# Two-layer gated causal attention with split-bfloat16 scores and an FP4 MLP

A Trainium2 kernel in raw Bass, and a series of changes to it. Each change is traced through the code, then its result is given.

The kernel normalizes 8 sequences of 512 tokens, prepares queries, keys and values, and runs attention twice, with a second preparation and an FP4 MLP between the two. Prepared queries and keys go to DRAM as split bfloat16 parts in `q_img` and `k_img`, and `load_qk` brings them back into `qm` and `kh`, one chunk of two pairs at a time. In `attention` the tensor engine fills score tiles once for the row maxima (`fill_a`) and once for the exponentials (`fill_b`); the vector engine reduces, the scalar engine does the exponentials and evacuations, gpsimd splits the maxima and copies values, and the sync engine issues the loads. Semaphores named per layer order the engines, and `sequences` emits a first turn, a loop body and a last turn. At startup `qm`, the ones rows of `kh`, `vh` and `ps_o` are filled by memsets, which the waits on `filled_in`, `q_zeroed` and `nparts_step` order before later use.

## The inputs

The reference program's inputs, by name, type and shape:

~~~text
L0_attn_x: float32 [8, 512, 128]
L0_attn_wq: float32 [128, 128]
L0_attn_bq: float32 [128]
L0_attn_wk: float32 [128, 128]
L0_attn_bk: float32 [128]
L0_attn_wv: float32 [128, 128]
L0_attn_bv: float32 [128]
L0_attn_wo: float32 [128, 128]
L0_attn_bo: float32 [128]
L0_attn_pw1: float32 [3, 64, 128]
L0_attn_pb1: float32 [3, 64]
L0_attn_pw2: float32 [3, 16, 64]
L0_attn_pb2: float32 [3, 16]
L0_attn_sw1: float32 [64, 128]
L0_attn_sb1: float32 [64]
L0_attn_sw2: float32 [3, 64]
L0_attn_sb2: float32 [3]
L0_ffn_W_r: float32 [128, 128]
L0_ffn_W_k: float32 [128, 128]
L0_ffn_W_v: float32 [128, 128]
L0_ffn_mu_r: float32 [128]
L0_ffn_mu_k: float32 [128]
L1_attn_wq: float32 [128, 32]
L1_attn_bq: float32 [32]
L1_attn_wqc: float32 [32, 0]
L1_attn_bqc: float32 [0]
L1_attn_wqr: float32 [128, 128]
L1_attn_bqr: float32 [128]
L1_attn_wkv: float32 [128, 32]
L1_attn_bkv: float32 [32]
L1_attn_wkr: float32 [128, 128]
L1_attn_bkr: float32 [128]
L1_attn_wkc: float32 [32, 0]
L1_attn_bkc: float32 [0]
L1_attn_wv: float32 [32, 128]
L1_attn_bv: float32 [128]
L1_attn_wo: float32 [128, 128]
L1_attn_bo: float32 [128]
L1_ffn_w_gate: float32 [352, 128]
L1_ffn_w_up: float32 [352, 128]
L1_ffn_w_down: float32 [128, 352]
~~~

## The kernel

This version passes the check below. Parts that the changes do not touch are left out, as marked.

~~~python
from contextlib import ExitStack
import numpy as np
import concourse.bass as bass
from concourse import mybir
F32 = mybir.dt.float32
BF16 = mybir.dt.bfloat16
I32 = mybir.dt.int32
ALU = mybir.AluOpType
ACT = mybir.ActivationFunctionType
AX = mybir.AxisListType
P = 128
NB = 8
T = 512
TT = T // P
D = 128
H = 16
HD = D // H
VW = HD + 1
PAIRS = H // 2
QKR = 6 * HD
SR = QKR + 3
UNITS = 6
UW = (4, 4, 2)
HC = P * sum(UW)
CH = 4
LEAD = 4
INNER = 352
WQ = 6 * D + INNER
QB = 16
MASKED = -1e9
BIG = 1e30
EPS = 1e-5
ROUND = 1.5 * 2.0 ** 22
# ... lines 34 to 39 left out
        self.n += 1
    def settle(self):
        self.eng.wait_ge(self.sem, self.base + self.n)
    def at(self, base):
        self.base, self.n = base, 0
def bc(ap, axis, n):
    a = ap.unsqueeze(axis)
    shape = list(a.shape)
    shape[axis] = n
    return a.broadcast_to(shape)
def sequences(eng, turn):
    turn(0, first=True, last=False)
    with eng.Fori(1, NB - 1) as n:
        turn(n, first=False, last=False)
    turn(NB - 1, first=False, last=True)
def build(nc, a, out):
    ctx = ExitStack()
    def sb(name, shape, dt=F32):
        return ctx.enter_context(nc.sbuf_tensor(name, shape, dt))
    def sem(name):
        return ctx.enter_context(nc.semaphore(name))
    with ctx:
        x = sb("x", [P, NB * TT, D])
        mean = sb("mean", [P, NB * TT])
        rstd = sb("rstd", [P, NB * TT])
        ident = sb("ident", [P, P])
        tri = sb("tri", [P, 3, P])
        identb = sb("identb", [P, P], BF16)
        maskq = sb("maskq", [P, 2, P], BF16)
        maskk = sb("maskk", [P, 2, P], BF16)
        ones = sb("ones", [P, P])
# ... lines 71 to 82 left out
        q_img = nc.dram_tensor("q_img", [NB, PAIRS, 2 * QKR, T], BF16).ap()
        k_img = nc.dram_tensor("k_img", [NB, PAIRS, 2 * QKR, T], BF16).ap()
        with nc.Block() as blk:
            cs = sem("const_step")
            @blk.sync
            def _(sp):
                for b in range(NB):
                    sp.dma_start(x[:, TT * b:TT * b + TT, :],
                                 a["x"][b].rearrange("(t p) d -> p t d", p=P)).then_inc(x_in, 16)
                sp.dma_start(w1[:, :, :], a["w1"]).then_inc(const_in, 16)
                sp.wait_ge(const_in, 7 * 16)
                sp.wait_ge(x_in, NB * 16)
            @blk.scalar
            def _(act):
                act.dma_start(nlater[:, :], a["nlater"]).then_inc(const_in, 16)
                act.dma_start(ident[:, :], a["ident"]).then_inc(const_in, 16)
                act.dma_start(tri[:, :, :], a["tri"]).then_inc(const_in, 16)
                act.dma_start(colb[:, :], a["colb"]).then_inc(const_in, 16)
                act.dma_start(rowb[:, :, :], a["rowb"].partition_broadcast(P)).then_inc(const_in, 16)
                act.dma_start(w0[:, :, :], a["w0"]).then_inc(const_in, 16)
            @blk.vector
            def _(dve):
                nc.vector.memset(ones[:, :], 1.0).then_inc(cs, 1)
                dve.wait_ge(const_in, 7 * 16)
                nc.vector.tensor_copy(identb[:, :], ident[:, :]).then_inc(cs, 1)
                for m, k in ((maskq, 0), (maskk, 1)):
                    nc.vector.tensor_copy(m[:, :, :], bc(tri[:, k, :], 1, 2)).then_inc(cs, 1)
        layer_norm_stats(nc, sem, sb, 0, x, mean, rstd)
        head_gates(nc, sem, a, x, mean, rstd, ones, ident, colb, gpos, qscale, qbias)
        prepare_layer0(nc, sem, x, mean, rstd, ones, ident, tri, rowb, colb, w0, qscale, qbias,
                       v_all, later, q_img, k_img)
        attention(nc, sem, 0, x, ident, identb, maskq, maskk, w0[:, 3, :], gpos, nlater, v_all, later,
                  q_img, k_img, ones)
        layer_norm_stats(nc, sem, sb, 1, x, mean, rstd)
        prepare_layer1(nc, sem, a, x, mean, rstd, ones, ident, rowb, colb, w1, v_all, q_img, k_img)
        fp4_mlp(nc, sem, a, x, mean, rstd, ident, rowb)
        attention(nc, sem, 1, x, ident, identb, maskq, maskk, w1[:, 4, :], gpos, nlater, v_all, later,
                  q_img, k_img, ones)
        with nc.Block() as blk:
            @blk.sync
            def _(sp):
                stored = sem("stored")
                for b in range(NB):
                    sp.dma_start(out[b].rearrange("(t p) d -> p t d", p=P),
                                 x[:, TT * b:TT * b + TT, :]).then_inc(stored, 16)
                sp.wait_ge(stored, NB * 16)
def layer_norm_stats(nc, sem, sb, layer, x, mean, rstd):
    with ExitStack() as c:
        half = c.enter_context(nc.sbuf_tensor(f"half{layer}", [P, NB * TT, 6], F32))
        var = c.enter_context(nc.sbuf_tensor(f"var{layer}", [P, NB * TT], F32))
        tmp = c.enter_context(nc.sbuf_tensor(f"lntmp{layer}", [P, NB * TT], F32))
        ln_step, var_ready, sqrt_ready = sem(f"ln_step{layer}"), sem(f"var_ready{layer}"), sem(f"sqrt_ready{layer}")
        with nc.Block() as blk:
            @blk.vector
            def _(dve):
# ... lines 138 to 153 left out
                dve.wait_ge(sqrt_ready, 1)
                nc.vector.reciprocal(rstd[:, :], tmp[:, :]).then_inc(ln_step, 1)
            @blk.scalar
            def _(act):
                act.wait_ge(var_ready, 1)
                nc.scalar.activation(tmp[:, :], var[:, :], ACT.Sqrt).then_inc(sqrt_ready, 1)
def normalize(nc, line, n, xn, x, mean, rstd):
    m = mean[:, bass.ds(n * TT, TT)].unsqueeze(2).broadcast_to([P, TT, D])
    r = rstd[:, bass.ds(n * TT, TT)].unsqueeze(2).broadcast_to([P, TT, D])
# ... lines 163 to 165 left out
def head_gates(nc, sem, a, x, mean, rstd, ones, ident, colb, gpos, qscale, qbias):
    DH = D // 2
    NP = 3
    NL = NP + NP * H
    with ExitStack() as c:
        def sb(name, shape):
            return c.enter_context(nc.sbuf_tensor(name, shape, F32))
# ... lines 173 to 180 left out
        ps_m = c.enter_context(nc.psum_tensor("ps_m", [P, 512], F32))
        ps_h = c.enter_context(nc.psum_tensor("ps_h", [P, 512], F32))
        ps_l = c.enter_context(nc.psum_tensor("ps_l", [P, 512], F32))
        ps_g = c.enter_context(nc.psum_tensor("ps_g", [P, 512], F32))
        ps_b = c.enter_context(nc.psum_tensor("ps_b", [P, 512], F32))
# ... lines 186 to 191 left out
            def _(sp):
                sp.dma_start(g1[:, :, :], a["g1"]).then_inc(gate_in, 16)
                sp.dma_start(g1b[:, :], a["g1b"]).then_inc(gate_in, 16)
                sp.dma_start(g2[:, :], a["g2"]).then_inc(gate_in, 16)
                sp.dma_start(g2b[:, :], a["g2b"].partition_broadcast(NB)).then_inc(gate_in, 16)
                sp.dma_start(onehot[:, :, :], a["onehot"]).then_inc(gate_in, 16)
                sp.wait_ge(gate_in, 5 * 16)
# ... lines 199 to 266 left out
            def _(act):
                act.wait_ge(gate_in, 5 * 16)
                act.wait_ge(hid_pre, 1)
                for p in range(1 + NP):
                    nc.scalar.activation(hid[:, p, :], ps_h[0:DH, p * NB:p * NB + NB], ACT.Gelu, bias=g1b[:, p:p + 1]).then_inc(hid_ready, 1)
                act.wait_ge(lg_ready, 1)
                nc.scalar.activation(lg[:, :], lg[:, :], ACT.Exp).then_inc(exp_ready, 1)
# ... lines 274 to 281 left out
Q_PARTS = (0, 0, 0, 1, 1, 2)
K_PARTS = (0, 1, 2, 0, 1, 0)
# ... lines 284 to 287 left out
STORED = 16 * 6
def prepare_layer0(nc, sem, x, mean, rstd, ones, ident, tri, rowb, colb, w0, qscale, qbias, v_all, later, q_img, k_img):
    with ExitStack() as c:
        def sb(name, shape, dt=F32):
            return c.enter_context(nc.sbuf_tensor("c_" + name, shape, dt))
        def bank(name):
            return c.enter_context(nc.psum_tensor("c_" + name, [P, 512], F32))
# ... lines 295 to 310 left out
        with nc.Block() as blk:
            @blk.vector
            def _(dve):
# ... lines 314 to 324 left out
                def turn(n, first, last):
# ... lines 326 to 337 left out
                    nc.vector.tensor_tensor(v_all[:, bass.ds(n, 1), :].rearrange("p a (t d) -> p (a t) d", t=TT),
                                            ps_v[:, :].rearrange("p (t d) -> p t d", t=TT), bc(rowb[:, 0, :], 1, TT), ALU.add).then_inc(s["v_ready"], 1)
                    if not last:
                        normalized(n + 1)
# ... lines 342 to 354 left out
            def _(act):
                act.wait_ge(s["init"], 2)
                def copy_xt(n, first=False):
                    act.wait_ge(s["xn_read"], n + 1)
                    if not first:
# ... lines 360 to 363 left out
                def turn(n, first, last):
                    act.wait_ge(s["xt_ready"], n + 1)
                    nc.scalar.activation(shift[:, :], xt[:, 1:T + 1], ACT.Identity, scale=colb[:, 2:3]).then_inc(s["shifted"], 1)
                    nc.scalar.activation(shift2[:, :], xt[:, 1:T + 1], ACT.Identity, scale=colb[:, 3:4]).then_inc(s["shifted"], 1)
                    act.wait_ge(s["k_mm"], n + 1)
                    if not first:
                        act.wait_ge(s["k_split"], n)
                    nc.scalar.activation(kf[:, :], ps_k[:, :], ACT.Identity, bias=colb[:, 1:2]).then_inc(s["k_ready"], 1)
                    act.wait_ge(s["q_ready"], n + 1)
                    if not first:
# ... lines 374 to 383 left out
                    act.wait_ge(s["l_mm"], n + 1)
                    nc.scalar.activation(later[:, bass.ds(n, 1), :].rearrange("p a c -> p (a c)"), ps_l[:, :], ACT.Identity).then_inc(s["l_read"], 1)
                    act.wait_ge(s["r_mm"], n + 1)
                    if not first:
# ... lines 388 to 390 left out
            @blk.gpsimd
            def _(pool):
                def turn(n, first, last):
                    pool.wait_ge(s["q_round"], 2 * n + 1)
                    nc.gpsimd.tensor_tensor(qrest[:, :], qf[:, :], qp[:, 0, :], ALU.subtract).then_inc(s["q_rest"], 1)
                    pool.wait_ge(s["kr_ready"], n + 1)
                    if not first:
                        pool.wait_ge(s["f_mm"], n)
                    nc.gpsimd.tensor_tensor(ka[:, :], kr[:, :], kr[:, :], ALU.mult).then_inc(s["ka_ready"], 1)
                    pool.wait_ge(s["q_round"], 2 * n + 2)
                    nc.gpsimd.tensor_tensor(qp[:, 2, :], qrest[:, :], qp[:, 1, :], ALU.subtract).then_inc(s["q_split"], 1)
                    pool.wait_ge(s["mix_ready"], n + 1)
                    if not first:
                        pool.wait_ge(s["x_done"], n)
                    mt = mixb[:, :].rearrange("p (t d) -> p t d", t=TT)
                    nc.gpsimd.tensor_tensor(mt, mix[:, :].rearrange("p (t d) -> p t d", t=TT), bc(rowb[:, 1, :], 1, TT), ALU.add).then_inc(s["mix_read"], 1)
                    pool.wait_ge(s["mix_read"], n + 1)
                    nc.gpsimd.tensor_tensor(x[:, bass.ds(n * TT, TT), :], x[:, bass.ds(n * TT, TT), :], mt, ALU.add).then_inc(s["x_done"], 1)
                sequences(pool, turn)
            @blk.sync
            def _(sp):
                def turn(n, first, last):
                    sp.wait_ge(s["q_split"], n + 1)
                    store_parts(sp, q_img, n, qp, Q_PARTS, s["q_stored"])
                    sp.wait_ge(s["k_split"], n + 1)
                    store_parts(sp, k_img, n, kp, K_PARTS, s["k_stored"])
                sequences(sp, turn)
                sp.wait_ge(s["q_stored"], NB * STORED)
                sp.wait_ge(s["k_stored"], NB * STORED)
            @blk.tensor
            def _(pe):
                def transpose_xn(n, first=False):
                    pe.wait_ge(s["xn_ready"], n + 1)
                    if not first:
# ... lines 425 to 429 left out
                def turn(n, first, last):
                    pe.wait_ge(s["xt_ready"], n + 1)
                    if not first:
                        pe.wait_ge(s["q_ready"], n)
                    nc.tensor.matmul(ps_q[:, :], w0[:, 0, :], xt[:, 1:T + 1], start=True, stop=True).then_inc(s["q_mm"], 1)
                    if not first:
                        pe.wait_ge(s["k_ready"], n)
                    nc.tensor.matmul(ps_k[:, :], w0[:, 1, :], xt[:, 1:T + 1], start=True, stop=True).then_inc(s["k_mm"], 1)
                    if not first:
                        pe.wait_ge(s["v_ready"], n)
# ... lines 440 to 443 left out
                    if not first:
                        pe.wait_ge(s["kr_ready"], n)
                    nc.tensor.matmul(ps_c[:, :], w0[:, 5, :], xk[:, :], start=True, stop=True).then_inc(s["c_mm"], 1)
                    if not first:
                        pe.wait_ge(s["r_ready"], n)
# ... lines 449 to 469 left out
def attention(nc, sem, layer, x, ident, identb, maskq, maskk, wo, gpos, nlater, v_all, later, q_img, k_img, ones):
    L = f"a{layer}_"
    QUADS = CH
    with ExitStack() as c:
        def sb(name, shape, dt=F32):
            return c.enter_context(nc.sbuf_tensor(L + name, shape, dt))
# ... lines 476 to 480 left out
        nrest = sb("nrest", [P, TT, 4])
        nparts = sb("nparts", [P, TT, 2, 3, 2], BF16)
        nrows = sb("nrows", [12, T], BF16)
        marg = sb("marg", [P, CH, TT, 4])
        mexp = sb("mexp", [P, CH, TT, 4])
        outt = sb("outt", [P, T])
        share, total = sb("share", [P, TT, 4, VW]), sb("total", [P, TT, 4, VW])
        rec = sb("rec", [P, 2, TT, 4])
        heads = sb("heads", [P, TT, D])
        headst = sb("headst", [P, T])
        ps_a = c.enter_context(nc.psum_tensor(L + "ps_a", [P, 2, T], F32))
        ps_b = c.enter_context(nc.psum_tensor(L + "ps_b", [P, 2, T], F32))
        ps_o = c.enter_context(nc.psum_tensor(L + "ps_o", [P, 2, T], F32))
        ps_n = c.enter_context(nc.psum_tensor(L + "ps_n", [P, 2 * T], BF16))
        ps_w = c.enter_context(nc.psum_tensor(L + "ps_w", [P, T], F32))
        names = ("filled_in q_zeroed a_filled a_reduced max_step nmax_ready nparts_step nparts_ready nparts_read marg_ready "
                 "mexp_ready nrows_ready nrows_in b_filled b_exped v_ready pv_done outt_ready outt_read post_step "
                 "outputs_ready heads_read headst_ready wo_done x_added").split()
        s = {k: sem(L + k) for k in names}
        qk_in = [sem(f"{L}qk_in{i}") for i in range(CH)]
        STEPS_MAX = 4 if layer == 0 else 0
        STEPS_POST = 4 if layer == 0 else 1
        def zero(n, k=0):
            return isinstance(n, int) and n == 0 and k <= 0
        with nc.Block() as blk:
            @blk.tensor
            def _(pe):
                def score_unit(ps, parts, diag, mask, filled):
                    for stationary, moving, at in parts:
                        nc.tensor.matmul(ps[:, at:at + moving.shape[-1]], stationary, moving, start=(at == 0), stop=False, skip_group_check=True)
                    nc.tensor.matmul(diag, identb[:, :], mask, start=False, stop=True, skip_group_check=True).then_inc(filled, 1)
                def fill_a(n, g, u):
                    unit = (PAIRS * n + g) * UNITS + u
                    if u == 0 and g % 2 == 0:
                        pe.wait_ge(qk_in[g // 2], (n + 1) * 48)
                    if not zero(n, g * UNITS + u - 1):
                        pe.wait_ge(s["a_reduced"], unit - 1)
                    ps, h = ps_a[:, u % 2, :], 2 * g + u // 3
                    def tile(i, at):
                        return qm[0:2 * QKR, h, i * P:i * P + P], kh[0:2 * QKR, g, 0:(i + 1) * P], at
                    parts, diag, mask = (([tile(3, 0)], ps[:, 3 * P:T], maskq[:, 0, :]),
                                         ([tile(2, 0), tile(0, 3 * P)], ps[:, 2 * P:T], maskq[:, :, :].rearrange("p a b -> p (a b)")),
                                         ([tile(1, 0)], ps[:, P:2 * P], maskq[:, 0, :]))[u % 3]
                    score_unit(ps, parts, diag, mask, s["a_filled"])
                def fill_b(n, g, u):
                    unit = (PAIRS * n + g) * UNITS + u
                    if u == 0 and g % 2 == 0:
                        pe.wait_ge(s["nrows_in"], (CH * n + g // 2 + 1) * 32)
                    if not zero(n, g * UNITS + u - 1):
                        pe.wait_ge(s["b_exped"], unit - 1)
# ... lines 531 to 537 left out
                def column(j):
                    return (0, T, 2 * T, T + 3 * P)[j]
# ... lines 540 to 552 left out
                def transpose_max(n, ch):
                    pe.wait_ge(s["nparts_ready"], CH * n + ch + 1)
                    if not zero(n, ch):
                        pe.wait_ge(s["nrows_ready"], CH * n + ch)
                    for i in range(TT):
                        last = nc.tensor.transpose(ps_n[0:12, i * P:i * P + P], nparts[:, i, :, :, :].rearrange("p a s g -> p (a s g)"), identb[:, :])
                    last.then_inc(s["nparts_read"], 1)
                def transpose_quad(n, q):
                    pe.wait_ge(s["outt_ready"], QUADS * n + q + 1)
                    if q > 0:
                        pe.wait_ge(s["outputs_ready"], QUADS * n + q)
                    elif not zero(n):
                        pe.wait_ge(s["x_added"], n)
                    for t in range(TT):
                        last = nc.tensor.transpose(ps_w[:, t * P:t * P + P], outt[:, t * P:t * P + P], ident[:, :])
                    last.then_inc(s["outt_read"], 1)
                def transpose_heads(n):
                    pe.wait_ge(s["outputs_ready"], QUADS * (n + 1))
                    for t in range(TT):
                        last = nc.tensor.transpose(ps_w[:, t * P:t * P + P], heads[:, t, :], ident[:, :])
                    last.then_inc(s["heads_read"], 1)
                def project_out(n):
                    pe.wait_ge(s["headst_ready"], n + 1)
                    for t in range(TT):
                        last = nc.tensor.matmul(ps_w[:, t * P:t * P + P], headst[:, t * P:t * P + P], wo, start=True, stop=True)
                    last.then_inc(s["wo_done"], 1)
                pe.wait_ge(s["filled_in"], 2)
                for g in range(LEAD):
                    for u in range(UNITS):
                        fill_a(0, g, u)
                transpose_max(0, 0)
                def before(n, g):
                    return (n, (g - 2) // 2) if g >= 2 else (n - 1, QUADS - 1)
                def turn(n, first, last):
                    for g in range(PAIRS):
                        for u in range(UNITS):
                            ga = g + LEAD
                            if not (last and ga >= PAIRS):
                                fill_a(n if ga < PAIRS else n + 1, ga % PAIRS, u)
                            fill_b(n, g, u)
                            if u == 4 and g % 2 == 0 and not (last and g == PAIRS - 2):
                                ch = (g + 2) // 2
                                transpose_max(n if ch < CH else n + 1, ch % CH)
                            if u in (0, 3) and not (first and g < 2):
                                pv(*before(n, g), 2 * (g % 2) + u // 3)
                            if u == 5 and g % 2 == 0 and not (first and g < 4):
                                if g >= 4:
                                    transpose_quad(n, g // 2 - 2)
                                else:
                                    transpose_quad(n - 1, g // 2 + 2)
                            if g == 3 and not first and u == 4:
                                transpose_heads(n - 1)
                            if g == 4 and not first and u == 1:
                                project_out(n - 1)
                sequences(pe, turn)
                transpose_quad(NB - 1, 2)
                for j in range(TT):
                    pv(NB - 1, 3, j)
                transpose_quad(NB - 1, 3)
                transpose_heads(NB - 1)
                project_out(NB - 1)
            @blk.vector
            def _(dve):
                for ch in range(CH):
                    nc.vector.memset(qm[:, 4 * ch:4 * ch + 4, :], 0.0).then_inc(s["q_zeroed"], 1)
                nc.vector.memset(ps_o[:, :, :], 0.0).then_inc(s["filled_in"], 1)
                line = Line(dve, s["max_step"])
                post = Line(dve, s["post_step"])
                def reduce_a(n, g, u):
                    unit = (PAIRS * n + g) * UNITS + u
                    w = UW[u % 3]
                    dve.wait_ge(s["a_filled"], unit + 1)
                    nc.vector.tensor_reduce(mpart[:, (g // 2) % 2, g % 2, u * TT:u * TT + w],
                                            ps_a[:, u % 2, 0:w * P].rearrange("p (b k) -> p b k", b=w), AX.X, ALU.max).then_inc(s["a_reduced"], 1)
                def maxima(n, ch, first):
                    mu = mpart[:, ch % 2, :, :].rearrange("p g (u r) -> p g u r", u=UNITS)
                    nm = nmax[:, ch, :, :].rearrange("p i (g h) -> p i g h", h=2)
                    dve.wait_ge(s["a_reduced"], (PAIRS * n + 2 * ch + 2) * UNITS)
                    if not first:
                        dve.wait_ge(s["nparts_ready"], CH * (n - 1) + ch + 1)
                    ops = [nc.vector.tensor_reduce(nm[:, i, :, :], mu[:, :, u:UNITS:3, 0:i + 1], AX.X, ALU.max, negate=True)
                           for i, u in ((3, 0), (2, 1), (1, 2))]
# ... lines 635 to 638 left out
                    else:
                        for op in ops:
                            op.then_inc(s["nmax_ready"], 1)
                def maxima_gated(n, ch):
                    line.at((CH * n + ch + 1) * STEPS_MAX)
                    line.settle()
                    gp = gpos[:, bass.ds(n, 1), 4 * ch:4 * ch + 4].broadcast_to([P, TT, 4])
                    nc.vector.tensor_tensor(nmax[:, ch, :, :], nmax[:, ch, :, :], gp, ALU.min).then_inc(s["nmax_ready"], 1)
                def outputs(n, q, first, step):
                    o = ps_w[:, :].rearrange("p (i h r) -> p i h r", i=TT, h=4)[:, :, :, 0:VW]
# ... lines 649 to 686 left out
                def turn(n, first, last):
                    for g in range(PAIRS):
                        ga = g + LEAD
                        for u in range(UNITS):
                            if not (last and ga >= PAIRS):
                                reduce_a(n if ga < PAIRS else n + 1, ga % PAIRS, u)
                            if layer == 0 and u == 0 and g % 2 == 0 and not (last and g == PAIRS - 2):
                                ch = (g + 2) // 2
                                maxima_gated(n if ch < CH else n + 1, ch % CH)
                            if g == 4 and u == 3 and not first:
                                add_x(n - 1)
                            if g % 2 == 1 and u < 4 and g >= 5:
                                outputs(n, (g - 5) // 2, first, u)
                            if g % 2 == 1 and u < 4 and g < 5 and not first:
                                outputs(n - 1, (g + 3) // 2, False, u)
                        if ga % 2 == 1 and not (last and ga >= PAIRS):
                            ch = ga % PAIRS // 2
                            maxima(n if ga < PAIRS else n + 1, ch, first and ga < PAIRS)
# ... lines 705 to 710 left out
            def _(act):
# ... lines 712 to 719 left out
                def max_rows(n, ch, first):
                    act.wait_ge(s["nparts_read"], CH * n + ch + 1)
                    if not (first and ch == 0):
                        act.wait_ge(s["nrows_in"], (CH * n + ch) * 32)
                    nc.scalar.activation(nrows[:, :], ps_n[0:12, 0:T], ACT.Identity).then_inc(s["nrows_ready"], 1)
                    if layer == 0:
                        act.wait_ge(s["marg_ready"], CH * n + ch + 1)
                        if not first:
                            act.wait_ge(s["outputs_ready"], QUADS * (n - 1) + ch + 1)
# ... lines 729 to 738 left out
                def turn(n, first, last):
                    for g in range(PAIRS):
                        for u in range(UNITS):
                            exp_b(n, g, u)
                            if u == 5 and g % 2 == 0 and not (last and g == PAIRS - 2):
                                ch = (g + 2) // 2
                                max_rows(n if ch < CH else n + 1, ch % CH, first and ch < CH)
                            if u == 1 and g % 2 == 0:
                                if g >= 4:
                                    evacuate(n, g // 2 - 2)
                                elif not first:
                                    evacuate(n - 1, g // 2 + 2)
                            if u == 5 and g == 3 and not first:
                                copy_heads(n - 1)
                sequences(act, turn)
                evacuate(NB - 1, 2)
                evacuate(NB - 1, 3)
                copy_heads(NB - 1)
            @blk.gpsimd
            def _(pool):
                nc.gpsimd.memset(vh[:, :, :, :], 1.0).then_inc(s["nparts_step"], 1)
                pool.wait_ge(s["nparts_step"], 1)
                nc.gpsimd.memset(kh[2 * QKR:2 * SR, :, :], 1.0).then_inc(s["filled_in"], 1)
                pool.wait_ge(s["filled_in"], 2)
                line = Line(pool, s["nparts_step"])
                def split_max(n, ch, first):
                    nm = nmax[:, ch, :, :]
                    part = lambda k: nparts[:, :, :, k, :].rearrange("p i h g -> p i g h")
                    as4 = lambda ap: ap.rearrange("p i (g h) -> p i g h", h=2)
                    one = ones[:, 0:16].rearrange("p (i g h) -> p i g h", i=TT, g=2)
                    line.at((CH * n + ch) * 3 + 1)
                    pool.wait_ge(s["nmax_ready"], (CH * n + ch + 1) * (1 if layer == 0 else 4))
                    if not (first and ch == 0):
                        pool.wait_ge(s["nparts_read"], CH * n + ch)
                    line.step(nc.gpsimd.tensor_tensor(part(0), as4(nm), one, ALU.mult))
                    line.settle()
                    line.step(nc.gpsimd.tensor_tensor(as4(nrest[:, :, :]), as4(nm), part(0), ALU.subtract))
                    line.settle()
                    line.step(nc.gpsimd.tensor_tensor(part(1), as4(nrest[:, :, :]), one, ALU.mult))
                    line.settle()
                    if layer == 0:
                        if not first:
                            pool.wait_ge(s["mexp_ready"], CH * (n - 1) + ch + 1)
                        gp = gpos[:, bass.ds(n, 1), 4 * ch:4 * ch + 4].broadcast_to([P, TT, 4])
                        nc.gpsimd.tensor_tensor(marg[:, ch, :, :], nm, gp, ALU.subtract).then_inc(s["marg_ready"], 1)
                    nc.gpsimd.tensor_tensor(part(2), as4(nrest[:, :, :]), part(1), ALU.subtract).then_inc(s["nparts_ready"], 1)
                def copy_v(n, q, first):
                    if not first:
                        pool.wait_ge(s["pv_done"], QUADS * (n - 1) + q + 1)
                    src = v_all[:, bass.ds(n, 1), :].rearrange("p a (i h d) -> p (a i) h d", i=TT, h=H)
                    nc.gpsimd.tensor_copy(vh[:, :, 4 * q:4 * q + 4, 0:HD], src[:, :, 4 * q:4 * q + 4, :]).then_inc(s["v_ready"], 1)
                def turn(n, first, last):
                    for ch in range(1, CH):
                        split_max(n, ch, first)
                        copy_v(n, ch, first)
                    if not last:
                        split_max(n + 1, 0, False)
                        copy_v(n + 1, 0, False)
                split_max(0, 0, True)
                copy_v(0, 0, True)
                sequences(pool, turn)
            @blk.sync
            def _(sp):
                def load_qk(n, ch, first=False):
                    k_src = k_img[n][2 * ch:2 * ch + 2, :, :].rearrange("g r t -> r g t")
                    sp.dma_start(kh[0:2 * QKR, 2 * ch:2 * ch + 2, :], k_src).then_inc(qk_in[ch], 16)
                    if first:
                        sp.wait_ge(s["q_zeroed"], ch + 1)
                    for h in range(2):
                        q_src = q_img[n][2 * ch:2 * ch + 2, h * QKR:(h + 1) * QKR, :].rearrange("g r t -> r g t")
                        sp.dma_start(qm[h * QKR:(h + 1) * QKR, 4 * ch + h:4 * ch + 4:2, :], q_src).then_inc(qk_in[ch], 16)
                def place_max(n, ch):
                    sp.wait_ge(s["nrows_ready"], CH * n + ch + 1)
                    for h in range(2):
                        sp.dma_start(qm[2 * QKR + 3 * h:2 * QKR + 3 * h + 3, 4 * ch + h:4 * ch + 4:2, :], nrows[6 * h:6 * h + 6, :]).then_inc(s["nrows_in"], 16)
                for ch in range(CH):
                    load_qk(0, ch, first=True)
                place_max(0, 0)
                def turn(n, first, last):
                    for g in range(1, PAIRS, 2):
                        ch = (g + 1) // 2
                        if not (last and ch == CH):
                            place_max(n if ch < CH else n + 1, ch % CH)
                        if not last:
                            sp.wait_ge(s["b_filled"], (PAIRS * n + g + 1) * UNITS)
                            load_qk(n + 1, ch - 1)
                sequences(sp, turn)
def prepare_layer1(nc, sem, a, x, mean, rstd, ones, ident, rowb, colb, w1, v_all, q_img, k_img):
    LAT = 32
    with ExitStack() as c:
        def sb(name, shape, dt=F32):
            return c.enter_context(nc.sbuf_tensor("f_" + name, shape, dt))
        def bank(name):
            return c.enter_context(nc.psum_tensor("f_" + name, [P, 512], F32))
# ... lines 833 to 845 left out
        with nc.Block() as blk:
            @blk.sync
            def _(sp):
                sp.dma_start(rot[:, :, :], a["rot"]).then_inc(s["w_in"], 16)
                sp.dma_start(wkv[:, :], a["wkv"]).then_inc(s["w_in"], 16)
                sp.dma_start(bkv[:, :], a["bkv"]).then_inc(s["w_in"], 16)
                sp.dma_start(wv[:, :], a["wv"]).then_inc(s["w_in"], 16)
                def turn(n, first, last):
                    sp.wait_ge(s["q_split"], n + 1)
                    store_parts(sp, q_img, n, qp, Q_PARTS, s["q_stored"])
                    sp.wait_ge(s["k_split"], n + 1)
                    store_parts(sp, k_img, n, kp, K_PARTS, s["k_stored"])
                sequences(sp, turn)
                sp.wait_ge(s["q_stored"], NB * STORED)
                sp.wait_ge(s["k_stored"], NB * STORED)
            @blk.tensor
            def _(pe):
                pe.wait_ge(s["w_in"], 64)
                def transpose_xn(n, first=False):
                    pe.wait_ge(s["xn_ready"], n + 1)
                    if not first:
                        pe.wait_ge(s["xt_ready"], n)
                    for t in range(TT):
                        done = nc.tensor.transpose(ps_t[:, t * P:t * P + P], xn[:, t, :], ident[:, :])
                    done.then_inc(s["xn_read"], 1)
                transpose_xn(0, first=True)
                def turn(n, first, last):
                    pe.wait_ge(s["xt_ready"], n + 1)
                    if not first:
                        pe.wait_ge(s["lat_ready"], n)
                    nc.tensor.matmul(ps_l[0:LAT, :], wkv[:, :], xt[:, :], start=True, stop=True).then_inc(s["l_mm"], 1)
                    for k in range(4):
                        if k == 0:
                            if not first:
                                pe.wait_ge(s["rotated"], n * 4)
                        nc.tensor.matmul(ps_r[k][:, :], w1[:, k, :], xt[:, :], start=True, stop=True).then_inc(s["r_mm"], 1)
                    if not last:
                        transpose_xn(n + 1)
                    pe.wait_ge(s["lat_ready"], n + 1)
                    if not first:
                        pe.wait_ge(s["v_ready"], n)
                    for t in range(TT):
                        done = nc.tensor.matmul(ps_v[:, t * P:t * P + P], lat[:, t * P:t * P + P], wv[:, :], start=True, stop=True)
                    done.then_inc(s["v_mm"], 1)
                sequences(pe, turn)
            @blk.scalar
            def _(act):
                act.wait_ge(s["w_in"], 64)
                def copy_xt(n, first=False):
                    act.wait_ge(s["xn_read"], n + 1)
                    if not first:
# ... lines 897 to 922 left out
            def _(dve):
                dve.wait_ge(s["w_in"], 64)
                line = Line(dve, s["dve_step"])
                norm = Line(dve, s["norm_step"])
                def normalized(n, first=False):
                    norm.at(n)
                    if not first:
                        dve.wait_ge(s["xn_read"], n)
                    normalize(nc, norm, n, xn, x, mean, rstd).then_inc(s["xn_ready"], 1)
                normalized(0, first=True)
                def turn(n, first, last):
                    for k, (dst, ready) in enumerate(((qc, "q_ready"), (qs, "q_sum"), (kc, "k_ready"), (ks, "k_sum"))):
                        dve.wait_ge(s["r_mm"], n * 4 + k + 1)
                        if not first:
                            dve.wait_ge(s[ready], n)
                        nc.vector.scalar_tensor_tensor(dst[:, :], ps_r[k][:, :], colb[:, 4 + k:5 + k], rot[:, k % 2, :],
                                                       ALU.add, ALU.mult).then_inc(s["rotated"], 1)
                    if not last:
                        normalized(n + 1)
                    dve.wait_ge(s["v_mm"], n + 1)
                    nc.vector.tensor_tensor(v_all[:, bass.ds(n, 1), :].rearrange("p a (t d) -> p (a t) d", t=TT),
                                            ps_v[:, :].rearrange("p (t d) -> p t d", t=TT), bc(rowb[:, 2, :], 1, TT), ALU.add).then_inc(s["v_ready"], 1)
                    line.at(n * 3)
                    dve.wait_ge(s["k_ready"], n + 1)
                    if not first:
                        dve.wait_ge(s["k_stored"], n * STORED)
                    split_parts(nc, line, kp, kf, krest).then_inc(s["k_split"], 1)
                    assert line.n == 3
                sequences(dve, turn)
            @blk.gpsimd
            def _(pool):
                def turn(n, first, last):
                    pool.wait_ge(s["rotated"], n * 4 + 2)
                    nc.gpsimd.tensor_tensor(qc[:, :], qc[:, :], qs[:, :], ALU.add).then_inc(s["q_sum"], 1)
                    pool.wait_ge(s["rotated"], n * 4 + 4)
                    nc.gpsimd.tensor_tensor(kc[:, :], kc[:, :], ks[:, :], ALU.add).then_inc(s["k_sum"], 1)
                    pool.wait_ge(s["q_round"], 2 * n + 1)
                    nc.gpsimd.tensor_tensor(qrest[:, :], qf[:, :], qp[:, 0, :], ALU.subtract).then_inc(s["q_rest"], 1)
                    pool.wait_ge(s["q_round"], 2 * n + 2)
                    nc.gpsimd.tensor_tensor(qp[:, 2, :], qrest[:, :], qp[:, 1, :], ALU.subtract).then_inc(s["q_split"], 1)
                sequences(pool, turn)
def scale_blocks(line, v, am, sc, src, y):
# ... lines 965 to 986 left out
def fp4_mlp(nc, sem, a, x, mean, rstd, ident, rowb):
    X_STEPS, H_STEPS, W_STEPS = 10, 8, 10
    KT = [(0, P), (P, P), (2 * P, INNER - 2 * P)]
    with ExitStack() as c:
        def sb(name, shape, dt=F32):
            return c.enter_context(nc.sbuf_tensor("g_" + name, shape, dt))
        def bank(name):
            return c.enter_context(nc.psum_tensor("g_" + name, [P, 512], F32))
# ... lines 995 to 1009 left out
            def _(sp):
                sp.dma_start(wr[:, :], a["wfp4"]).then_inc(s["w_in"], 16)
# ... lines 1012 to 1038 left out
                def turn(n, first, last):
                    base = X_STEPS + n * (X_STEPS + H_STEPS)
                    if not last:
                        quantize_x(n + 1, base)
                    dve.wait_ge(s["h_tile"], n * TT + TT)
                    if not first:
                        dve.wait_ge(s["h_t"], n * TT)
                    line.at(base + (0 if last else X_STEPS))
                    scale_blocks(line, nc.vector, ham[:, :], hsc[:, :], h[:, :], hy[:, :])
                    if not last:
                        gated(n + 1, (0, 1))
                    round_fp4(line, nc.vector, hy[:, :], hp[:, :]).then_inc(s["h_rounded"], 1)
                    assert line.n == H_STEPS
                    if not first:
                        add_down(n - 1)
                    if not last:
                        gated(n + 1, (2, 3))
# ... lines 1056 to 1060 left out
            def _(pool):
                def scale_x(n):
                    pool.wait_ge(s["x_rounded"], n + 1)
                    dequantize(nc.gpsimd, xy[:, :], xsc[:, :]).then_inc(s["x_quant"], 1)
                def add_bo(n):
                    pool.wait_ge(s["x_done"], n + 1)
                    xs = x[:, bass.ds(n * TT, TT), :]
                    nc.gpsimd.tensor_tensor(xs, xs, bc(rowb[:, 3, :], 1, TT), ALU.add).then_inc(s["x_bo"], 1)
                def turn(n, first, last):
                    if not last:
                        scale_x(n + 1)
                    pool.wait_ge(s["h_rounded"], n + 1)
                    dequantize(nc.gpsimd, hy[:, :], hsc[:, :]).then_inc(s["h_quant"], 1)
                    if not first:
                        add_bo(n - 1)
                scale_x(0)
                sequences(pool, turn)
                add_bo(NB - 1)
# ... lines 1079 to 1119 left out
                def turn(n, first, last):
                    if not last:
                        transpose_x(n + 1)
                        for t in range(TT):
                            gate_up(n + 1, t, False)
                    all_down(n, first)
# ... lines 1126 to 1154 left out
                def turn(n, first, last):
                    if not last:
                        copy_x(n + 1)
                        for t in range(TT):
                            silu(n + 1, t, False)
                    copy_h(n, first)
# ... lines 1161 to 1204 left out
def kernel(**inputs):
# ... lines 1206 to 1209 left out
    aps = {k: nc.dram_tensor(f"in_{k}", v.shape, mybir.dt.from_np(v.dtype), kind="ExternalInput").ap() for k, v in arrays.items()}
    out = nc.dram_tensor("out", (NB, T, D), F32, kind="ExternalOutput").ap()
# ... lines 1212 to 1215 left out
~~~

## The check

Each version is built for the chip and then run in the instruction-level simulator with its race detector on. The run must end, and the outputs must be finite and agree with the reference within bounds. A version can fail by a data race (a PSUM bank conflict among them), a semaphore race, a deadlock, NaN or inf, wrong values, a read of memory that it has not written, or a refusal by the build. The simulator fills memory that was never written with NaN and refuses most reads of bytes that still belong to an earlier tile.

## Change 1, to the kernel above

~~~diff
--- before.py
+++ after.py
@@ -52,7 +52,7 @@
     with eng.Fori(1, NB - 1) as n:
         turn(n, first=False, last=False)
     turn(NB - 1, first=False, last=True)
-def build(nc, a, out):
+def build(nc, a, out, stop=99):
     ctx = ExitStack()
     def sb(name, shape, dt=F32):
         return ctx.enter_context(nc.sbuf_tensor(name, shape, dt))
@@ -493,7 +493,7 @@
         ps_o = c.enter_context(nc.psum_tensor(L + "ps_o", [P, 2, T], F32))
         ps_n = c.enter_context(nc.psum_tensor(L + "ps_n", [P, 2 * T], BF16))
         ps_w = c.enter_context(nc.psum_tensor(L + "ps_w", [P, T], F32))
-        names = ("filled_in q_zeroed a_filled a_reduced max_step nmax_ready nparts_step nparts_ready nparts_read marg_ready "
+        names = ("filled_in a_filled a_reduced max_step nmax_ready nparts_step nparts_ready nparts_read marg_ready "
                  "mexp_ready nrows_ready nrows_in b_filled b_exped v_ready pv_done outt_ready outt_read post_step "
                  "outputs_ready heads_read headst_ready wo_done x_added").split()
         s = {k: sem(L + k) for k in names}
@@ -576,7 +576,7 @@
                     for t in range(TT):
                         last = nc.tensor.matmul(ps_w[:, t * P:t * P + P], headst[:, t * P:t * P + P], wo, start=True, stop=True)
                     last.then_inc(s["wo_done"], 1)
-                pe.wait_ge(s["filled_in"], 2)
+                pe.wait_ge(s["filled_in"], 4)
                 for g in range(LEAD):
                     for u in range(UNITS):
                         fill_a(0, g, u)
@@ -613,8 +613,7 @@
                 project_out(NB - 1)
             @blk.vector
             def _(dve):
-                for ch in range(CH):
-                    nc.vector.memset(qm[:, 4 * ch:4 * ch + 4, :], 0.0).then_inc(s["q_zeroed"], 1)
+                nc.vector.memset(qm[:, 0:H // 2, :], 0.0).then_inc(s["filled_in"], 1)
                 nc.vector.memset(ps_o[:, :, :], 0.0).then_inc(s["filled_in"], 1)
                 line = Line(dve, s["max_step"])
                 post = Line(dve, s["post_step"])
@@ -756,10 +755,10 @@
                 copy_heads(NB - 1)
             @blk.gpsimd
             def _(pool):
+                nc.gpsimd.memset(kh[:, :, :], 1.0).then_inc(s["filled_in"], 1)
+                nc.gpsimd.memset(qm[:, H // 2:H, :], 0.0).then_inc(s["filled_in"], 1)
                 nc.gpsimd.memset(vh[:, :, :, :], 1.0).then_inc(s["nparts_step"], 1)
                 pool.wait_ge(s["nparts_step"], 1)
-                nc.gpsimd.memset(kh[2 * QKR:2 * SR, :, :], 1.0).then_inc(s["filled_in"], 1)
-                pool.wait_ge(s["filled_in"], 2)
                 line = Line(pool, s["nparts_step"])
                 def split_max(n, ch, first):
                     nm = nmax[:, ch, :, :]
@@ -799,11 +798,9 @@
                 sequences(pool, turn)
             @blk.sync
             def _(sp):
-                def load_qk(n, ch, first=False):
+                def load_qk(n, ch):
                     k_src = k_img[n][2 * ch:2 * ch + 2, :, :].rearrange("g r t -> r g t")
                     sp.dma_start(kh[0:2 * QKR, 2 * ch:2 * ch + 2, :], k_src).then_inc(qk_in[ch], 16)
-                    if first:
-                        sp.wait_ge(s["q_zeroed"], ch + 1)
                     for h in range(2):
                         q_src = q_img[n][2 * ch:2 * ch + 2, h * QKR:(h + 1) * QKR, :].rearrange("g r t -> r g t")
                         sp.dma_start(qm[h * QKR:(h + 1) * QKR, 4 * ch + h:4 * ch + 4:2, :], q_src).then_inc(qk_in[ch], 16)
@@ -811,8 +808,9 @@
                     sp.wait_ge(s["nrows_ready"], CH * n + ch + 1)
                     for h in range(2):
                         sp.dma_start(qm[2 * QKR + 3 * h:2 * QKR + 3 * h + 3, 4 * ch + h:4 * ch + 4:2, :], nrows[6 * h:6 * h + 6, :]).then_inc(s["nrows_in"], 16)
+                sp.wait_ge(s["filled_in"], 4)
                 for ch in range(CH):
-                    load_qk(0, ch, first=True)
+                    load_qk(0, ch)
                 place_max(0, 0)
                 def turn(n, first, last):
                     for g in range(1, PAIRS, 2):
~~~

The change merges the startup fills of `qm` and `kh` under `filled_in`, shares them between the vector and gpsimd engines, drops `q_zeroed`, and adds an unused `stop` parameter. Two things are to be checked: whether the two `qm` memsets together cover every slot that `q_zeroed` guarded, and whether a `filled_in` count of 4 implies that every fill of `qm` and `kh` is complete before `load_qk` writes there.

The removed loop zeroed `qm[:, 4 * ch:4 * ch + 4, :]` for `ch` 0 to 3, which is slots 0 to 15. With `H = 16`, the vector memset of `qm[:, 0:H // 2, :]` covers slots 0 to 7 and the gpsimd memset of `qm[:, H // 2:H, :]` covers slots 8 to 15. The ranges are disjoint and leave no slot out. The name `q_zeroed` goes from `names`, from the memsets and from `load_qk` together.

Four printed memsets raise `filled_in` by 1 each: `qm` and `ps_o` on the vector engine, `kh` and `qm` on gpsimd. None has a wait before it in its block. The Trainium skill's page "PSUM — Partial Sum Buffer" states that an increment attached to an engine instruction fires on its completion, so a count of 4 means that all four are done. `sp.wait_ge(s["filled_in"], 4)` stands before `load_qk(0, ch)`, so the DMAs into `kh[0:2 * QKR, ...]` and `qm` follow every fill. No printed gpsimd line after these fills touches `kh` or `qm`, and the gpsimd fills, like the operands of the printed gpsimd lines after them, all start at partition 0, so the removed pool wait leaves nothing unordered.

Verdict: it passes the check.

Result: the version passed the check.

## Change 2, to the kernel above

~~~diff
--- before.py
+++ after.py
@@ -613,8 +613,7 @@
                 project_out(NB - 1)
             @blk.vector
             def _(dve):
-                for ch in range(CH):
-                    nc.vector.memset(qm[:, 4 * ch:4 * ch + 4, :], 0.0).then_inc(s["q_zeroed"], 1)
+                nc.vector.memset(qm[:, 0:H // 2, :], 0.0).then_inc(s["filled_in"], 1)
                 nc.vector.memset(ps_o[:, :, :], 0.0).then_inc(s["filled_in"], 1)
                 line = Line(dve, s["max_step"])
                 post = Line(dve, s["post_step"])
~~~

The change replaces the vector engine's four `qm` memsets, which signal `q_zeroed`, with one memset over `0:H // 2` that signals `filled_in`. Two things are to be checked: whether each `q_zeroed` count awaited in `load_qk` is still produced, and whether every row of `qm` that `fill_a` and `fill_b` read, in all `H` slots, has been written by then.

The removed loop held the only printed increments of `q_zeroed`, while `load_qk(0, ch, first=True)` still awaits `ch + 1`. The sync engine issues the first `kh` DMA and parks at a count of 0. The new memset covers slots 0 to 7 of 16, and nothing zeroes slots 8 to 15, where a `q_src` DMA would fill 48 of the 96 rows that `fill_a` reads. Neither place is where the kernel breaks first: `qk_in[0]` gets 16 of 48, so `fill_a` reads nothing, and a parked sync engine counts as a deadlock only when every other engine has stopped too.

Before that, at startup, stand the waits on `filled_in`. It now has three increments: `qm` and `ps_o` on the vector engine, `kh[2 * QKR:2 * SR, :, :]` on the pool. `pool.wait_ge(s["filled_in"], 2)` once needed both of two. Now the two vector memsets satisfy it with the `kh` memset unfinished, and so do `qm` and `kh` with `ps_o` unfinished. The tensor wait at 2 has the same gap. The count no longer says which writes are complete, a semaphore race.

Verdict: it fails with a semaphore race.

Result: the version failed with a semaphore race.

~~~text
SemaphoreRace: Pool (I-3826) waits for semaphore $149 a0_filled_in >= 2, which can be met by DVE (I-2462) (incremented it to 1), DVE (I-2463) (incremented it to 2) and also by DVE (I-2462) (incremented it to 1), Pool (I-3824) (incremented it to 3): on hardware the wait may pass after either.
~~~

## Change 3, to the kernel above

This one passes the check and is taken as given; later changes start from it.

~~~diff
--- before.py
+++ after.py
@@ -52,7 +52,7 @@
     with eng.Fori(1, NB - 1) as n:
         turn(n, first=False, last=False)
     turn(NB - 1, first=False, last=True)
-def build(nc, a, out):
+def build(nc, a, out, stop=99):
     ctx = ExitStack()
     def sb(name, shape, dt=F32):
         return ctx.enter_context(nc.sbuf_tensor(name, shape, dt))
@@ -108,16 +108,21 @@
                 for m, k in ((maskq, 0), (maskk, 1)):
                     nc.vector.tensor_copy(m[:, :, :], bc(tri[:, k, :], 1, 2)).then_inc(cs, 1)
         layer_norm_stats(nc, sem, sb, 0, x, mean, rstd)
-        head_gates(nc, sem, a, x, mean, rstd, ones, ident, colb, gpos, qscale, qbias)
-        prepare_layer0(nc, sem, x, mean, rstd, ones, ident, tri, rowb, colb, w0, qscale, qbias,
-                       v_all, later, q_img, k_img)
-        attention(nc, sem, 0, x, ident, identb, maskq, maskk, w0[:, 3, :], gpos, nlater, v_all, later,
-                  q_img, k_img, ones)
-        layer_norm_stats(nc, sem, sb, 1, x, mean, rstd)
-        prepare_layer1(nc, sem, a, x, mean, rstd, ones, ident, rowb, colb, w1, v_all, q_img, k_img)
-        fp4_mlp(nc, sem, a, x, mean, rstd, ident, rowb)
-        attention(nc, sem, 1, x, ident, identb, maskq, maskk, w1[:, 4, :], gpos, nlater, v_all, later,
-                  q_img, k_img, ones)
+        if stop > 1:
+            head_gates(nc, sem, a, x, mean, rstd, ones, ident, colb, gpos, qscale, qbias)
+            prepare_layer0(nc, sem, x, mean, rstd, ones, ident, tri, rowb, colb, w0, qscale, qbias,
+                           v_all, later, q_img, k_img)
+        if stop > 2:
+            attention(nc, sem, 0, x, ident, identb, maskq, maskk, w0[:, 3, :], gpos, nlater, v_all, later,
+                      q_img, k_img, ones)
+        if stop > 3:
+            layer_norm_stats(nc, sem, sb, 1, x, mean, rstd)
+            prepare_layer1(nc, sem, a, x, mean, rstd, ones, ident, rowb, colb, w1, v_all, q_img, k_img)
+        if stop > 4:
+            fp4_mlp(nc, sem, a, x, mean, rstd, ident, rowb)
+        if stop > 5:
+            attention(nc, sem, 1, x, ident, identb, maskq, maskk, w1[:, 4, :], gpos, nlater, v_all, later,
+                      q_img, k_img, ones)
         with nc.Block() as blk:
             @blk.sync
             def _(sp):
~~~

## Change 4, on top of change 3

~~~diff
--- before.py
+++ after.py
@@ -581,7 +581,7 @@
                     for t in range(TT):
                         last = nc.tensor.matmul(ps_w[:, t * P:t * P + P], headst[:, t * P:t * P + P], wo, start=True, stop=True)
                     last.then_inc(s["wo_done"], 1)
-                pe.wait_ge(s["filled_in"], 2)
+                pe.wait_ge(s["filled_in"], 4)
                 for g in range(LEAD):
                     for u in range(UNITS):
                         fill_a(0, g, u)
@@ -618,8 +618,7 @@
                 project_out(NB - 1)
             @blk.vector
             def _(dve):
-                for ch in range(CH):
-                    nc.vector.memset(qm[:, 4 * ch:4 * ch + 4, :], 0.0).then_inc(s["q_zeroed"], 1)
+                nc.vector.memset(qm[:, 0:H // 2, :], 0.0).then_inc(s["filled_in"], 1)
                 nc.vector.memset(ps_o[:, :, :], 0.0).then_inc(s["filled_in"], 1)
                 line = Line(dve, s["max_step"])
                 post = Line(dve, s["post_step"])
@@ -761,10 +760,10 @@
                 copy_heads(NB - 1)
             @blk.gpsimd
             def _(pool):
+                nc.gpsimd.memset(kh[:, :, :], 1.0).then_inc(s["filled_in"], 1)
+                nc.gpsimd.memset(qm[:, H // 2:H, :], 0.0).then_inc(s["filled_in"], 1)
                 nc.gpsimd.memset(vh[:, :, :, :], 1.0).then_inc(s["nparts_step"], 1)
                 pool.wait_ge(s["nparts_step"], 1)
-                nc.gpsimd.memset(kh[2 * QKR:2 * SR, :, :], 1.0).then_inc(s["filled_in"], 1)
-                pool.wait_ge(s["filled_in"], 2)
                 line = Line(pool, s["nparts_step"])
                 def split_max(n, ch, first):
                     nm = nmax[:, ch, :, :]
@@ -804,11 +803,9 @@
                 sequences(pool, turn)
             @blk.sync
             def _(sp):
-                def load_qk(n, ch, first=False):
+                def load_qk(n, ch):
                     k_src = k_img[n][2 * ch:2 * ch + 2, :, :].rearrange("g r t -> r g t")
                     sp.dma_start(kh[0:2 * QKR, 2 * ch:2 * ch + 2, :], k_src).then_inc(qk_in[ch], 16)
-                    if first:
-                        sp.wait_ge(s["q_zeroed"], ch + 1)
                     for h in range(2):
                         q_src = q_img[n][2 * ch:2 * ch + 2, h * QKR:(h + 1) * QKR, :].rearrange("g r t -> r g t")
                         sp.dma_start(qm[h * QKR:(h + 1) * QKR, 4 * ch + h:4 * ch + 4:2, :], q_src).then_inc(qk_in[ch], 16)
@@ -816,8 +813,9 @@
                     sp.wait_ge(s["nrows_ready"], CH * n + ch + 1)
                     for h in range(2):
                         sp.dma_start(qm[2 * QKR + 3 * h:2 * QKR + 3 * h + 3, 4 * ch + h:4 * ch + 4:2, :], nrows[6 * h:6 * h + 6, :]).then_inc(s["nrows_in"], 16)
+                sp.wait_ge(s["filled_in"], 4)
                 for ch in range(CH):
-                    load_qk(0, ch, first=True)
+                    load_qk(0, ch)
                 place_max(0, 0)
                 def turn(n, first, last):
                     for g in range(1, PAIRS, 2):
~~~

The change splits the startup fills of `qm` and `kh` between the vector and gpsimd engines, counts them on `filled_in`, and holds the tensor and sync engines until it reaches 4. Two things are to be checked: whether exactly four increments of `filled_in` occur without depending on either waiter, and whether each first DMA into `qm` or `kh` follows every memset of the bytes it writes.

Four printed memsets raise `filled_in` by 1 each: `qm[:, 0:H // 2, :]` and `ps_o[:, :, :]` on the vector engine, `kh[:, :, :]` and `qm[:, H // 2:H, :]` on gpsimd. They open their blocks with no wait before them, and the pool's own wait at 2 is gone. The count reaches 4 whatever the tensor and sync engines do, and only with all four complete.

`load_qk(0, ch)` writes rows 0 to 95 of `kh`, all under the `kh` memset, and `qm` slots `4 * ch` to `4 * ch + 3`: the vector half for `ch` 0 and 1, the pool half for 2 and 3. `sp.wait_ge(s["filled_in"], 4)` precedes these DMAs and `place_max`. The Trainium skill's page "DMA: Bandwidth & Descriptors" places such waits on the issuing sequencer, before dispatch. The gpsimd memsets of `kh`, `qm` and `vh` run without a wait between them, but they write different tensors and all start at partition 0. By the Trainium skill's page "GPSIMD Engine Reference" each core serves its own 16 partitions, so no two cores write the same ones.

Verdict: it passes the check.

Result: the version passed the check.
